# First batch norm: channel statistics taken from the PSUM sums, with the scale and bias folded into the moments afterwards

A Trainium2 kernel in raw Bass, reviewed for correctness before it was run.

## The reference

~~~python
import numpy as np
import jax
import jax.numpy as jnp
def _softmax(x, axis=-1):
    return jax.nn.softmax(x, axis=axis)
def _gelu(x):
    return jax.nn.gelu(x, approximate=True)
def _silu(x):
    return jax.nn.silu(x)
def _sigmoid(x):
    return jax.nn.sigmoid(x)
def _layernorm(x, axis=-1, eps=1e-05):
    m = jnp.mean(x, axis=axis, keepdims=True)
    v = jnp.var(x, axis=axis, keepdims=True)
    return (x - m) / jnp.sqrt(v + eps)
def _scatter_add(tgt, idx, src, axis=0):
    return tgt.at[idx].add(src)
def _segment_sum(src, seg, n):
    return jax.ops.segment_sum(src, seg, n)
kernel_name = 'mk_adj_resnorm_d2_adj_r2_01cb90'
def setup_inputs(seed: int=0):
    np.random.seed(seed)
    _w = jnp.asarray
    def _rec_inputs():
        import jax
        import jax.numpy as jnp
        _gk = jax.random.key(seed)
        x = -0.0003929 + 0.9999 * jax.random.normal(jax.random.fold_in(_gk, 1), (128, 128, 128), jnp.float32)
        _a = jax.random.bernoulli(jax.random.fold_in(_gk, 2), 0.125, (128, 128))
        _a = jnp.logical_or(_a, jnp.swapaxes(_a, -1, -2))
        _a = jnp.logical_or(_a, jnp.eye(128, dtype=bool))
        _af = _a.astype(jnp.float32)
        _af = _af * jax.random.uniform(jax.random.fold_in(_gk, 3), (128, 128), jnp.float32, 0.05, 1)
        adj = _af
        return (x, adj)
    x, adj = _rec_inputs()
    def _L0_gnn_setup():
        import jax, jax.numpy as jnp
        import numpy as np
        EPS = 1e-05
        def _batchnorm(x, gamma, beta):
            mu = jnp.mean(x, axis=0)
            var = jnp.var(x, axis=0)
            return (x - mu) * jax.lax.rsqrt(var + EPS) * gamma + beta
        key = jax.random.key(seed)
        ks = jax.random.split(key, 4)
        b, n, d, h, o = (32, 1024, 128, 256, 128)
        features = jax.random.normal(ks[0], (b, n, d), dtype=jnp.float32)
        A = jax.random.uniform(ks[1], (n, n), dtype=jnp.float32)
        lim1 = float(np.sqrt(6.0 / (d + h)))
        W1 = jax.random.uniform(ks[2], (h, d), minval=-lim1, maxval=lim1, dtype=jnp.float32)
        b1 = jnp.zeros((h,), jnp.float32)
        lim2 = float(np.sqrt(6.0 / (h + o)))
        W2 = jax.random.uniform(ks[3], (o, h), minval=-lim2, maxval=lim2, dtype=jnp.float32)
        b2 = jnp.zeros((o,), jnp.float32)
        g1 = jnp.ones((h,), jnp.float32)
        be1 = jnp.zeros((h,), jnp.float32)
        g2 = jnp.ones((o,), jnp.float32)
        be2 = jnp.zeros((o,), jnp.float32)
        return {'features': features, 'A': A, 'W1': W1, 'b1': b1, 'g1': g1, 'be1': be1, 'W2': W2, 'b2': b2, 'g2': g2, 'be2': be2}
    _L0_gnn_all = _L0_gnn_setup()
    _L0_gnn_in = {k: v for k, v in _L0_gnn_all.items() if k in ('W1', 'b1', 'g1', 'be1', 'W2', 'b2', 'g2', 'be2')}
    del _L0_gnn_all
    def _L1_gnn_setup():
        import jax, jax.numpy as jnp
        import numpy as np
        B, T, D, H = (64, 1024, 128, 128)
        MAX_SKIP = 4
        def _lstm_last(Wih, Whh, bih, bhh, xs):
            N, _, Hd = xs.shape
            bias = bih + bhh
            def step(carry, x_t):
                h, c = carry
                g = x_t @ Wih.T + h @ Whh.T + bias
                i, f, gg, o = jnp.split(g, 4, axis=-1)
                c = jax.nn.sigmoid(f) * c + jax.nn.sigmoid(i) * jnp.tanh(gg)
                h = jax.nn.sigmoid(o) * jnp.tanh(c)
                return ((h, c), None)
            init = (jnp.zeros((N, Hd), xs.dtype), jnp.zeros((N, Hd), xs.dtype))
            (h_last, _), _ = jax.lax.scan(step, init, jnp.swapaxes(xs, 0, 1))
            return h_last
        key = jax.random.key(seed)
        ks = jax.random.split(key, 8)
        s = 0.05
        x = jax.random.normal(ks[0], (B, T, D), jnp.float32)
        adj = jax.random.uniform(ks[1], (T, T), jnp.float32) / T
        Wg0 = jax.random.normal(ks[2], (D, H), jnp.float32) * s
        bg0 = jnp.zeros((H,), jnp.float32)
        Wg1 = jax.random.normal(ks[3], (H, H), jnp.float32) * s
        bg1 = jnp.zeros((H,), jnp.float32)
        Wih = jax.random.normal(ks[4], (MAX_SKIP, 4 * H, H), jnp.float32) * s
        Whh = jax.random.normal(ks[5], (MAX_SKIP, 4 * H, H), jnp.float32) * s
        bih = jax.random.normal(ks[6], (MAX_SKIP, 4 * H), jnp.float32) * s
        bhh = jax.random.normal(ks[7], (MAX_SKIP, 4 * H), jnp.float32) * s
        return dict(x=x, adj=adj, Wg0=Wg0, bg0=bg0, Wg1=Wg1, bg1=bg1, Wih=Wih, Whh=Whh, bih=bih, bhh=bhh)
    _L1_gnn_all = _L1_gnn_setup()
    _L1_gnn_in = {k: v for k, v in _L1_gnn_all.items() if k in ('Wg0', 'bg0', 'Wg1', 'bg1', 'Wih', 'Whh', 'bih', 'bhh')}
    del _L1_gnn_all
    return {'x': x, 'adj': adj, 'L0_gnn_W1': _L0_gnn_in['W1'], 'L0_gnn_b1': _L0_gnn_in['b1'], 'L0_gnn_g1': _L0_gnn_in['g1'], 'L0_gnn_be1': _L0_gnn_in['be1'], 'L0_gnn_W2': _L0_gnn_in['W2'], 'L0_gnn_b2': _L0_gnn_in['b2'], 'L0_gnn_g2': _L0_gnn_in['g2'], 'L0_gnn_be2': _L0_gnn_in['be2'], 'L1_gnn_Wg0': _L1_gnn_in['Wg0'], 'L1_gnn_bg0': _L1_gnn_in['bg0'], 'L1_gnn_Wg1': _L1_gnn_in['Wg1'], 'L1_gnn_bg1': _L1_gnn_in['bg1'], 'L1_gnn_Wih': _L1_gnn_in['Wih'], 'L1_gnn_Whh': _L1_gnn_in['Whh'], 'L1_gnn_bih': _L1_gnn_in['bih'], 'L1_gnn_bhh': _L1_gnn_in['bhh']}
def reference(x, adj, L0_gnn_W1, L0_gnn_b1, L0_gnn_g1, L0_gnn_be1, L0_gnn_W2, L0_gnn_b2, L0_gnn_g2, L0_gnn_be2, L1_gnn_Wg0, L1_gnn_bg0, L1_gnn_Wg1, L1_gnn_bg1, L1_gnn_Wih, L1_gnn_Whh, L1_gnn_bih, L1_gnn_bhh):
    import jax
    import jax.numpy as jnp
    def _L0_gnn_ref(features, A, W1, b1, g1, be1, W2, b2, g2, be2):
        import jax, jax.numpy as jnp
        import numpy as np
        EPS = 1e-05
        def _batchnorm(x, gamma, beta):
            mu = jnp.mean(x, axis=0)
            var = jnp.var(x, axis=0)
            return (x - mu) * jax.lax.rsqrt(var + EPS) * gamma + beta
        b, n, d = features.shape
        A_norm = A + jnp.eye(n, dtype=A.dtype)
        deg = jnp.sum(A_norm, axis=0) + jnp.sum(A_norm, axis=1) - jnp.diagonal(A_norm)
        dinv = jax.lax.rsqrt(deg)
        A_hat = A_norm * dinv[:, None] * dinv[None, :]
        agg = jnp.einsum('nm,bmd->bnd', A_hat, features)
        x = agg.reshape(-1, d)
        h = jax.nn.relu(_batchnorm(x @ W1.T + b1, g1, be1))
        out = h @ W2.T + b2
        out = _batchnorm(out, g2, be2)
        return out.reshape(b, n, -1)
    def _L1_gnn_ref(x, adj, Wg0, bg0, Wg1, bg1, Wih, Whh, bih, bhh):
        import jax, jax.numpy as jnp
        import numpy as np
        B, T, D, H = (64, 1024, 128, 128)
        MAX_SKIP = 4
        def _lstm_last(Wih, Whh, bih, bhh, xs):
            N, _, Hd = xs.shape
            bias = bih + bhh
            def step(carry, x_t):
                h, c = carry
                g = x_t @ Wih.T + h @ Whh.T + bias
                i, f, gg, o = jnp.split(g, 4, axis=-1)
                c = jax.nn.sigmoid(f) * c + jax.nn.sigmoid(i) * jnp.tanh(gg)
                h = jax.nn.sigmoid(o) * jnp.tanh(c)
                return ((h, c), None)
            init = (jnp.zeros((N, Hd), xs.dtype), jnp.zeros((N, Hd), xs.dtype))
            (h_last, _), _ = jax.lax.scan(step, init, jnp.swapaxes(xs, 0, 1))
            return h_last
        h = jax.nn.relu(jnp.einsum('ts,bsh->bth', adj, x @ Wg0 + bg0))
        h = jax.nn.relu(jnp.einsum('ts,bsh->bth', adj, h @ Wg1 + bg1))
        Bv, Tv, Hd = h.shape
        for p in range(1, MAX_SKIP + 1):
            nw = Tv // p
            wins = h[:, :nw * p, :].reshape(Bv * nw, p, Hd)
            last = _lstm_last(Wih[p - 1], Whh[p - 1], bih[p - 1], bhh[p - 1], wins)
            idx = jnp.arange(nw) * p + (p - 1)
            h = h.at[:, idx, :].set(last.reshape(Bv, nw, Hd))
        return h
    x = _layernorm(x + _L0_gnn_ref(x, adj, L0_gnn_W1, L0_gnn_b1, L0_gnn_g1, L0_gnn_be1, L0_gnn_W2, L0_gnn_b2, L0_gnn_g2, L0_gnn_be2), axis=-1)
    x = _layernorm(x + _L1_gnn_ref(x, adj, L1_gnn_Wg0, L1_gnn_bg0, L1_gnn_Wg1, L1_gnn_bg1, L1_gnn_Wih, L1_gnn_Whh, L1_gnn_bih, L1_gnn_bhh), axis=-1)
    return x
_drawn_inputs = setup_inputs
def setup_inputs(seed=0):
    import zlib
    import numpy as np
    out = dict(_drawn_inputs(seed))
    spreads = {'L0_gnn_b1': (0.0, 0.8),
     'L0_gnn_g1': (1.0, 0.2),
     'L0_gnn_be1': (0.0, 0.1),
     'L0_gnn_b2': (0.0, 0.8),
     'L0_gnn_g2': (1.0, 0.2),
     'L0_gnn_be2': (0.0, 0.1),
     'L1_gnn_bg0': (0.0, 0.1),
     'L1_gnn_bg1': (0.0, 0.1)}
    factors = {'L1_gnn_Whh': 7.666, 'L1_gnn_bih': 3.078, 'L1_gnn_bhh': 3.129}
    for name, (base, spread) in spreads.items():
        noise = np.random.default_rng([zlib.crc32(name.encode()), seed]).standard_normal(out[name].shape)
        drawn = base * np.exp(spread * noise) if base else spread * noise
        out[name] = jnp.asarray(drawn.astype(out[name].dtype))
    for name, factor in factors.items():
        out[name] = (out[name] * factor).astype(out[name].dtype)
    return out
~~~

## The kernel before

This version passed the check below.

Parts that the change does not touch are left out, as marked.

~~~python
from contextlib import ExitStack
from dataclasses import dataclass
import numpy as np
import concourse.bass as bass
from concourse import mybir
ALU = mybir.AluOpType
ACT = mybir.ActivationFunctionType
AX_X = mybir.AxisListType.X
F32 = mybir.dt.float32
F16 = mybir.dt.float16
P = 128
BANK = 512
CB = BANK // P
GB = 2 * CB
EPS = 1e-5
W_SCALE = 16.0
AGG_SCALE = 16.0
I, F, G, O = range(4)
T_TILE = 16
@dataclass(frozen=True)
class Unit:
    p: int
    tile: int
    s: int
    @property
    def first(self):
        return self.s == 0
    @property
    def last(self):
        return self.s == self.p - 1
    @property
    def kept(self):
        return self.p == 4 and self.last
    @property
    def windows(self):
        return min(CB, P // self.p - CB * self.tile)
    @property
    def cols(self):
        return BANK if self.p == 1 else self.windows * P
    @property
    def gates(self):
        return (G, I, O) if self.first else (G, I, F, O)
# ... lines 43 to 57 left out
N_EARLY, N_GROUPED = 2 * 16, 28
LATE = """
# ... lines 60 to 70 left out
def late_units():
    order = [Unit(*(int(k) for k in word.split("."))) for word in LATE.split()]
    done = {Unit(1, n, 0) for n in range(N_EARLY)}
    for u in order:
        needs = sources(u) + ([Unit(u.p, u.tile, u.s - 1)] if not u.first else
                              [Unit(u.p, u.tile - CELLS[u.p], u.p - 1)] if u.tile >= CELLS[u.p] else [])
        assert all(v in done for v in needs)
        done.add(u)
    assert len(done) == N_EARLY + 16 * 2 + 11 * 3 + 8 * 4
    return order
CELLS = {2: 3, 3: 3, 4: 4}
FILLS = [()] + [(2 * g, 2 * g + 1) for g in range(13)] + [(26,), (27,)]
UNITS = [Unit(1, n, 0) for n in range(N_EARLY)] + late_units()
NUMBER = {u: n for n, u in enumerate(UNITS)}
# ... lines 85 to 87 left out
EARLY_RING, LATE_RING = 3, 6
# ... lines 89 to 100 left out
LN_PIECES = [(0, 0, 4), (0, 4, 8)] + [(g, 0, 8) for g in range(1, 16)]
# ... lines 102 to 129 left out
TURNS, ADDS, MOMENTS = ln_slots()
def in_order(table):
    return [piece for n in sorted(table) for piece in table[n]]
TURN_ORDER, ADD_ORDER, MOMENT_ORDER = (in_order(t) for t in (TURNS, ADDS, MOMENTS))
TAIL = MOMENTS[len(UNITS) - 1]
N_TAIL = len(TAIL)
N_POOLED = len(MOMENT_ORDER) - N_TAIL
# ... lines 137 to 139 left out
def resnorm_gnn_kernel(nc, x, adj, W1, b1, g1, be1, W2, b2, g2, be2,
                       Wg0, bg0, Wg1, bg1, Wih, Whh, bih, bhh, out):
    B = x.shape[0]
    H1 = W1.shape[0] // P
    CHUNKS = B // CB
    GROUPS = B // GB
    GCOLS = GB * P
    PERIODS = Wih.shape[0]
    NG = 4 * PERIODS
    TILES = P // T_TILE
    assert x.shape[1:] == (P, P) and H1 == 2 and B == P and GROUPS == 16 and PERIODS == 4
    x_rows = x.rearrange("b n d -> n b d")
    x1_dram = nc.dram_tensor("x1_scratch", [B, P, P], F32, kind="Internal").ap()
    x1_rows = x1_dram.rearrange("b n d -> n b d")
    with ExitStack() as ctx:
        def sb(name, shape, dt=F32):
            return ctx.enter_context(nc.sbuf_tensor(name, shape, dt))
        def sem(name):
            return ctx.enter_context(nc.semaphore(name))
# ... lines 159 to 170 left out
        wg1_sb = sb("wg1_sb", [P, P])
        vec = sb("vec", [P, P])
        gate_bias = sb("gate_bias", [P, NG])
        small = sb("small", [P, 16])
# ... lines 175 to 178 left out
        whh = sb("whh", [P, 2, (NG - 4) * P], F16)
        st1 = sb("st1", [P, H1, CHUNKS, 6])
        st2 = sb("st2", [P, CHUNKS, 6])
        mean_var = sb("mean_var", [P, 3, 2])
        bn_scale = sb("bn_scale", [P, 3])
        bn_shift = sb("bn_shift", [P, 3])
        bn_rstd = sb("bn_rstd", [P, 3])
        store = sb("store", [P, H1, B * P])
        hist = store[:, 1, :].bitcast(F16).rearrange("p (s t b) -> p s t b", s=2, b=B)
        slots = store[:, 0, :].rearrange("p (k n) -> p k n", n=GCOLS)
        ring = sb("ring", [P, 6, GCOLS])
        x_in = ring[:, 0:2, :].rearrange("p k (j n) -> p (k j) n", n=BANK)
        aggT = ring[:, 2, :].bitcast(F16).rearrange("p (k s n) -> p k s n", k=2, s=2)
        res = [ring[:, k, :].rearrange("p (b n) -> p b n", b=GB) for k in range(4)]
# ... lines 193 to 202 left out
        for n, (p, k) in enumerate((p, k) for p, count in CELLS.items() for k in range(count)):
            cell_bufs[p, k] = slots[:, n // 2, n % 2 * BANK:(n % 2 + 1) * BANK]
            hid_bufs[p, k] = slots[:, 5 + n // 2, n % 2 * BANK:(n % 2 + 1) * BANK].bitcast(F16)\
                .rearrange("p (s n) -> p s n", s=2)
        work = sb("work", [P, 10, BANK])
        acts = work[:, 0:8, :].rearrange("p (k g) n -> p k g n", k=2)
        relu1 = [ring[:, k, :].rearrange("p (h n) -> p h n", h=H1) for k in (4, 5)] + \
            [work[:, k:k + H1, :] for k in (0, H1)]
        RELUS = 4
# ... lines 212 to 217 left out
        assert 2 * NG - 4 <= 28
        VB1, VG1, VBE1, VB2, VG2, VBE2, VIH, VHH, VBG0 = 0, 2, 4, 6, 7, 8, 9, 9 + NG, 9 + 2 * NG
        N_CONSTS = 8
        W_JOBS = (2 * NG - 4) // 4
        U1_BIAS_AT = 8
        W_BANK = (6, 7, 0, 1, 0, 1, 2)
        W_FIRST = 4
        W_LO_AT = [2 + 2 * job for job in range(W_FIRST)]
        W_LOAD_AT = [6 + 2 * job for job in range(W_JOBS)]
        act_warm = sb("act_warm", [P, 1])
        ln_stats = sb("ln_stats", [P, GB, 6])
        ln_mv = sb("ln_mv", [P, 2, 5, GB])
        end_stats = sb("end_stats", [P, 2, 4, CB, 6])
        end_mv = sb("end_mv", [P, TILES, 5, 4 * CB])
        ps = ctx.enter_context(nc.psum_tensor("ps", [P, 8, BANK], F32))
        OUT = (2, 3, 4, 5)
        U0, Z, H0, U1, GNN = (3, 4), (5, 6), (7, 3), (4, 5), (6, 7)
        TURN = 6
        ld_adj, ld_w12, ld_wg, ld_vec, ld_bg = (
            sem(f"ld_{n}") for n in ("adj", "w12", "wg", "vec", "bg"))
        ld_lstm = [sem(f"ld_lstm{job}") for job in range(W_JOBS)]
        consts_done, prep_pe, prep_dve, dinv_done = (
            sem(n) for n in ("consts_done", "prep_pe", "prep_dve", "dinv_done"))
        w_turned, w_hi_done, w_lo_done = sem("w_turned"), sem("w_hi_done"), sem("w_lo_done")
        x_loaded = [sem(f"x_loaded{k}") for k in range(4)]
        agg_summed, agg_hi_done, agg_lo_done = sem("agg_summed"), sem("agg_hi_done"), sem("agg_lo_done")
        chan_summed, chan_stored, chan_stats = sem("chan_summed"), sem("chan_stored"), sem("chan_stats")
        bn_moments, bn_rstd_done, bn_step, bn_ready, out_mean = (
            sem("bn_moments"), sem("bn_rstd_done"), sem("bn_step"), sem("bn_ready"), sem("out_mean"))
        relu_done, out_summed, out_stored, out_stats = (
            sem("relu_done"), sem("out_summed"), sem("out_stored"), sem("out_stats"))
        res_loaded = [sem(f"res_loaded{k}") for k in range(4)]
        x1_spilled = [sem(f"x1_spilled{k}") for k in range(4)]
        z_ready, z_turned, y_ready, y_stats, ln_var, ln_step, ln_rstd, x1_ready = (
            sem(n) for n in ("z_ready", "z_turned", "y_ready", "y_stats", "ln_var", "ln_step", "ln_rstd",
                             "x1_ready"))
        u0_summed, u0_copied = sem("u0_summed"), sem("u0_copied")
        h0_summed, h0_copied = sem("h0_summed"), sem("h0_copied")
        u1_summed, u1_copied = sem("u1_summed"), sem("u1_copied")
        gnn_summed, gnn_hi_done, gnn_lo_done = sem("gnn_summed"), sem("gnn_hi_done"), sem("gnn_lo_done")
        gate_summed, gate_done, cell_part, cell_done, tanh_done, hid_done, hi_done, lo_done = (
            sem(n) for n in ("gate_summed", "gate_done", "cell_part", "cell_done", "tanh_done", "hid_done",
                             "hi_done", "lo_done"))
        x1_loaded = [sem(f"x1_loaded{k}") for k in range(X1_RING)]
        h_turned, end_added, end_stats_done, end_step, end_var, end_rstd, end_scaled, tail_scaled = (
            sem(n) for n in ("h_turned", "end_added", "end_stats_done", "end_step", "end_var", "end_rstd",
                             "end_scaled", "tail_scaled"))
        out_written = [sem(f"out_written{k}") for k in range(X1_RING)]
        def split_weights(job):
            if job < PERIODS:
                return wih[:, :, job * BANK:(job + 1) * BANK]
            return whh[:, :, (job - PERIODS) * BANK:(job - PERIODS + 1) * BANK]
        def wait(eng, semaphore, count):
            if not isinstance(count, int) or count > 0:
                eng.wait_ge(semaphore, count)
        def columns(buffer, u):
            if u.blocked:
                return buffer[:, 0:BANK].rearrange("k (q t b) -> k t q b", q=4, b=CB)
            if u.p == 1:
                return buffer[:, 0:BANK].rearrange("k (t b) -> k t b", b=CB)
            return buffer[:, 0:u.cols].rearrange("k (w b) -> k w b", b=B)
        def gate_columns(buffer, u):
            if u.blocked:
                return buffer[:, 0:BANK].rearrange("k (g h n) -> k g h n", g=2, h=2)
            return columns(buffer, u)
        def unit_input(u, part):
# ... lines 284 to 305 left out
        def _(sp):
            sp.dma_start(adj_n[:], adj).then_inc(ld_adj, 16)
            def load_x(c, slot):
                wait(sp, agg_summed, c - 3)
                sp.dma_start(x_in[:, slot, :].rearrange("p (b d) -> p b d", b=CB),
                             x_rows[:, c * CB:(c + 1) * CB, :]).then_inc(x_loaded[slot], 16)
# ... lines 312 to 315 left out
            sp.wait_ge(consts_done, 1)
            for row, v in ((VB1, b1), (VG1, g1), (VBE1, be1), (VB2, b2), (VG2, g2), (VBE2, be2), (VBG0, bg0)):
                sp.dma_start(vec_rows[row:row + v.shape[0] // P, :],
                             v.rearrange("(r p) -> r p", p=P)).then_inc(ld_vec, 16)
# ... lines 320 to 335 left out
            def spill(g):
                sp.wait_ge(x1_ready, pieces_through(g))
                sp.dma_start(x1_rows[:, g * GB:(g + 1) * GB, :], res[g % 4]).then_inc(x1_spilled[g % 4], 16)
            sp.wait_ge(chan_summed, H1 * CHUNKS)
            for g in range(4):
                load_residual(g)
# ... lines 342 to 366 left out
                    .then_inc(out_written[tile % X1_RING], 16)
                if piece[1] == 3 and tile + X1_RING < TILES:
                    sp.wait_ge(out_written[tile % X1_RING], 32 * (tile // X1_RING + 1))
                    load_x1(tile + X1_RING)
            for k in range(X1_RING):
                sp.wait_ge(out_written[k], 32 * len(range(k, TILES, X1_RING)))
        @block.gpsimd
        def _(pool):
            nc.gpsimd.memset(vec_rows, 0.0).then_inc(consts_done, 1)
            nc.gpsimd.memset(ident[:], 0.0).then_inc(consts_done, 1)
            nc.gpsimd.memset(ident16[:], 0.0).then_inc(consts_done, 1)
            nc.gpsimd.memset(ones[:], 1.0).then_inc(consts_done, 1)
            nc.gpsimd.memset(minus_half[:], -0.5).then_inc(consts_done, 1)
            nc.gpsimd.memset(small[:], 0.0).then_inc(consts_done, 1)
            pool.wait_ge(consts_done, 6)
            for m in (ident, ident16):
                nc.gpsimd.affine_select(out=m[:], in_=m[:], compare_op=ALU.not_equal, fill=1.0, base=0,
                                        pattern=[[-1, P]], channel_multiplier=1).then_inc(consts_done, 1)
            pool.wait_ge(prep_dve, DEG_STEP)
            nc.gpsimd.tensor_tensor(small[:, 4:5], small[:, 3:4], minus_half[:, 0:1], ALU.pow)\
                .then_inc(dinv_done, 1)
            for k in range(H1 + 1):
                rstd = bn_rstd[:, k:k + 1]
                pool.wait_ge(bn_moments, k + 1)
                nc.gpsimd.tensor_scalar(rstd, mean_var[:, k, 1:2], EPS, 1.0, ALU.add, ALU.mult)\
                    .then_inc(bn_rstd_done, 1)
                pool.wait_ge(bn_rstd_done, 2 * k + 1)
                nc.gpsimd.tensor_tensor(rstd, rstd, minus_half[:, 0:1], ALU.pow).then_inc(bn_rstd_done, 1)
            for n, (g, b0, b1) in enumerate(LN_PIECES):
                mv = ln_mv[:, g % 2, :, :]
                pool.wait_ge(ln_var, n + 1)
                nc.gpsimd.tensor_tensor(mv[:, 4, b0:b1], mv[:, 3, b0:b1], minus_half[:, 0:b1 - b0], ALU.pow)\
                    .then_inc(ln_rstd, 1)
                if g == 0:
                    continue
                pool.wait_ge(ln_step, 4 * (n + 1))
                pool.wait_ge(ln_rstd, n + 1)
                if g == 1:
                    pool.wait_ge(x1_ready, n)
                for b in range(GB):
                    row = res[g % 4][:, b, :]
                    last = nc.gpsimd.tensor_scalar(row, row, mv[:, 1, b:b + 1], mv[:, 4, b:b + 1],
                                                   ALU.subtract, ALU.mult)
                last.then_inc(x1_ready, 1)
            for n, piece in enumerate(MOMENT_ORDER):
                tile, rows = piece[0], moment_rows(piece)
                cols = slice(rows.start * CB, rows.stop * CB)
                mv = end_mv[:, tile, :, :]
                pool.wait_ge(end_var, n + 1)
                nc.gpsimd.tensor_tensor(mv[:, 4, cols], mv[:, 3, cols], minus_half[:, 0:CB * len(rows)], ALU.pow)\
                    .then_inc(end_rstd, 1)
                if n >= N_POOLED:
# ... lines 419 to 421 left out
                for r in rows:
                    for m in range(CB):
                        row = x1_tile[tile % X1_RING][:, 4 * m + r, :]
                        k = r * CB + m
                        last = nc.gpsimd.tensor_scalar(row, row, mv[:, 1, k:k + 1], mv[:, 4, k:k + 1],
                                                       ALU.subtract, ALU.mult)
                last.then_inc(end_scaled, 1)
        @block.tensor
        def _(pe):
            pe.wait_ge(consts_done, N_CONSTS)
            pe.wait_ge(ld_adj, 16)
            nc.tensor.transpose(ps[:, 0, 0:P], adj_n[:], ident[:]).then_inc(prep_pe, 1)
            pe.wait_ge(ld_w12, 32)
            for j in range(4):
                last = nc.tensor.transpose(ps[:, 7, j * P:(j + 1) * P], w12_rows[:, j, :], ident[:])
            last.then_inc(prep_pe, 1)
            pe.wait_ge(prep_dve, SCALED_STEP)
            nc.tensor.transpose(ps[:, 4, 0:P], tmp_pp[:], ident[:]).then_inc(prep_pe, 1)
            def aggregate(c):
                pe.wait_ge(x_loaded[c % 4], 16 * (c // 4 + 1))
                wait(pe, agg_lo_done, c - 1)
                for b in range(CB):
                    last = nc.tensor.matmul(ps[:, c % 2, b * P:(b + 1) * P], x_in[:, c % 4, b * P:(b + 1) * P],
                                            ahatT[:], start=True, stop=True)
                last.then_inc(agg_summed, 1)
            def channels(c):
                pe.wait_ge(agg_hi_done, c + 1)
                wait(pe, chan_stored, H1 * (c - 1))
                acc = [ps[:, 2 + 2 * (c % 2) + h, :] for h in range(H1)]
                hi, lo = aggT[:, c % 2, 0, :], aggT[:, c % 2, 1, :]
                for h in range(H1):
                    cols = slice(h * P, (h + 1) * P)
                    nc.tensor.matmul(acc[h], w1T[:, 0, cols], hi, start=True, stop=False)
                    nc.tensor.matmul(acc[h], w1T[:, 1, cols], hi, start=False, stop=False)
                pe.wait_ge(agg_lo_done, c + 1)
                for h in range(H1):
                    nc.tensor.matmul(acc[h], w1T[:, 0, h * P:(h + 1) * P], lo, start=False, stop=True)\
                        .then_inc(chan_summed, 1)
            def turn_weights(job):
                pe.wait_ge(ld_lstm[job], 16)
                for j in range(4):
                    last = nc.tensor.transpose(ps[:, W_BANK[job], j * P:(j + 1) * P],
                                               lstm_rows[:, job * 4 + j, :], ident[:])
                last.then_inc(w_turned, 1)
            pe.wait_ge(prep_dve, AHAT_STEP)
            aggregate(0)
            pe.wait_ge(ld_vec, 9 * 16)
            nc.tensor.transpose(ps[:, 6, 0:P], vec_rows, ident[:]).then_inc(prep_pe, 1)
            nc.tensor.matmul(ps[:, 5, 0:P], ones[:], adjT[:], start=True, stop=True).then_inc(prep_pe, 1)
            pe.wait_ge(prep_dve, W1T_STEP)
            for c in range(CHUNKS):
                if c == 1:
                    pe.wait_ge(prep_dve, RS_STEP)
# ... lines 475 to 486 left out
            def second_layer(c):
                wait(pe, out_stored, c + 1 - len(OUT))
                for h in range(H1):
                    pe.wait_ge(relu_done, H1 * c + h + 1)
# ... lines 491 to 499 left out
            def lstm_unit(n):
# ... lines 501 to 510 left out
                def high_inputs(j):
                    wait(pe, gate_done, gate_before(GATE0[n] + j) + 1)
                    w_hi, w_lo = weights(wih, j)
                    nc.tensor.matmul(acc(j), w_hi, x_hi, start=True, stop=False)
# ... lines 515 to 553 left out
            def turn_z(g):
                for h in range(2):
                    pe.wait_ge(z_ready, 1 + h if g == 0 else g + 2)
                    wait(pe, y_ready, 2 * (g - 1) + h + 1)
                    if h == 0:
                        wait(pe, u1_copied, 2 * (g - 2))
                    else:
                        wait(pe, gnn_lo_done, 2 * (g - 3) + 1)
                    for b in range(CB):
                        last = nc.tensor.transpose(ps[:, Z[h], b * P:(b + 1) * P], z_slot(g)[:, h * CB + b, :],
                                                   ident[:])
                    last.then_inc(z_turned, 1)
            def mix_u0(g):
                for h in range(2):
                    pe.wait_ge(x1_ready, 1 + h if g == 0 else pieces_through(g))
                    wait(pe, h0_copied if h == 0 else u1_copied, 2 * g if h == 0 else 2 * g - 1)
                    for b in range(CB):
                        last = nc.tensor.matmul(ps[:, U0[h], b * P:(b + 1) * P], res[g % 4][:, h * CB + b, :],
                                                adjT[:], start=True, stop=True)
                    last.then_inc(u0_summed, 1)
            def layer_h0(g):
                for h in range(2):
                    pe.wait_ge(u0_copied, 2 * g + h + 1)
                    if h == 0:
                        wait(pe, gnn_lo_done, 2 * g)
                    nc.tensor.matmul(ps[:, H0[h], :], wg0_sb[:], z_slot(g)[:, h * CB:(h + 1) * CB, :].rearrange(
                        "p b n -> p (b n)"), start=True, stop=True).then_inc(h0_summed, 1)
            def layer_u1(g):
                for h in range(2):
                    pe.wait_ge(h0_copied, 2 * g + h + 1)
                    if h == 1:
                        wait(pe, y_ready, 2 * min(g + 2, GROUPS - 1) + 1)
                    for b in range(CB):
                        last = nc.tensor.matmul(ps[:, U1[h], b * P:(b + 1) * P], h0T[:, h * CB + b, :],
                                                wg1_sb[:], start=True, stop=True)
                    last.then_inc(u1_summed, 1)
            def mix_gnn(g):
                for h in range(2):
                    pe.wait_ge(u1_copied, 2 * g + h + 1)
                    if h == 0:
                        wait(pe, y_ready, 2 * min(g + 2, GROUPS - 1) + 2)
                    by_time = ps[:, GNN[h], :].rearrange("p (n b) -> p n b", b=CB)
                    for b in range(CB):
# ... lines 597 to 599 left out
            def turn_h(tile, r):
# ... lines 601 to 604 left out
                else:
                    pe.wait_ge(lo_done, halves_through(max(NUMBER[v] for v in sources(Unit(4, tile, 0)))))
                wait(pe, end_added, n - 1)
                for m in range(CB):
                    t = tile * T_TILE + 4 * m + r
# ... lines 610 to 640 left out
        def _(act):
            act.wait_ge(consts_done, 6)
            nc.scalar.activation(act_warm[:], ones[:, 0:1], ACT.Sigmoid)
            def agg_hi(c):
                act.wait_ge(agg_summed, c + 1)
                wait(act, chan_summed, H1 * (c - 1))
                nc.scalar.activation(aggT[:, c % 2, 0, :], ps[:, c % 2, :], ACT.Copy).then_inc(agg_hi_done, 1)
            def store_channels(c):
                for h in range(H1):
                    act.wait_ge(chan_summed, H1 * c + h + 1)
                    nc.scalar.activation(store[:, h, c * BANK:(c + 1) * BANK], ps[:, 2 + 2 * (c % 2) + h, :],
                                         ACT.Identity, bias=vec[:, VB1 + h:VB1 + h + 1],
                                         scale=1.0 / (AGG_SCALE * W_SCALE))\
                        .then_inc(chan_stored, 1)
            def weights_hi(job):
                act.wait_ge(w_turned, job + 1)
                nc.scalar.activation(split_weights(job)[:, 0, :], ps[:, W_BANK[job], :], ACT.Copy,
                                     scale=W_SCALE).then_inc(w_hi_done, 1)
            agg_hi(0)
            act.wait_ge(prep_dve, VEC_STEP)
# ... lines 661 to 666 left out
            def relu_chunk(c):
                wait(act, out_summed, c + 1 - RELUS)
                for h in range(H1):
                    if c == 0:
                        act.wait_ge(bn_ready, h + 1)
                    nc.scalar.activation(relu1[c % RELUS][:, h, :], store[:, h, c * BANK:(c + 1) * BANK], ACT.Relu,
                                         bias=bn_shift[:, h:h + 1], scale=bn_scale[:, h:h + 1])\
# ... lines 674 to 676 left out
            for job in range(W_FIRST, W_JOBS):
                weights_hi(job)
            act.wait_ge(bn_ready, H1 + 1)
            def gates(n, js=range(4)):
                u = UNITS[n]
# ... lines 682 to 705 left out
            def copy_u0(g, h):
                act.wait_ge(u0_summed, 2 * g + h + 1)
                nc.scalar.activation(slots[:, g, h * BANK:(h + 1) * BANK], ps[:, U0[h], :], ACT.Copy)\
                    .then_inc(u0_copied, 1)
            def hidden_hi(n):
# ... lines 711 to 713 left out
            def gnn_hi(g, h):
                act.wait_ge(gnn_summed, 2 * g + h + 1)
                nc.scalar.activation(gnn16(g)[:, 0, h, :], ps[:, GNN[h], :], ACT.Relu).then_inc(gnn_hi_done, 1)
            affine_z(0, slice(0, BANK))
            affine_z(0, slice(BANK, GCOLS))
            affine_z(1)
            affine_z(2)
# ... lines 721 to 743 left out
        def _(dve):
# ... lines 745 to 753 left out
            dve.wait_ge(ld_adj, 16)
            link(nc.vector.tensor_tensor(a_norm[:], adj_n[:], ident[:], ALU.add))
            step(nc.vector.reduce_sum(rsum, a_norm[:], AX_X))
            link(nc.vector.tensor_tensor(tmp_pp[:], a_norm[:], ident[:], ALU.mult))
            step(nc.vector.reduce_sum(diag, tmp_pp[:], AX_X))
            dve.wait_ge(prep_pe, 1)
            link(nc.vector.tensor_copy(adjT[:], ps[:, 0, 0:P]))
            link(nc.vector.tensor_tensor(tmp_pp[:], adjT[:], ident[:], ALU.add))
            link(nc.vector.reduce_sum(csum, tmp_pp[:], AX_X))
            link(nc.vector.tensor_tensor(deg, rsum, csum, ALU.add))
            link(nc.vector.tensor_tensor(deg, deg, diag, ALU.subtract))
            assert steps[0] == DEG_STEP
            dve.wait_ge(dinv_done, 1)
            link(nc.vector.tensor_scalar(tmp_pp[:], a_norm[:], dinv, None, ALU.mult))
            assert steps[0] == SCALED_STEP
            dve.wait_ge(prep_pe, 3)
            step(nc.vector.tensor_scalar(ahatT[:], ps[:, 4, 0:P], dinv, AGG_SCALE, ALU.mult, ALU.mult))
            assert steps[0] == AHAT_STEP
            link(nc.vector.tensor_scalar(w1T[:, 0, :], ps[:, 7, 0:H1 * P], W_SCALE, None, ALU.mult))
            step(nc.vector.scalar_tensor_tensor(w1T[:, 1, :], ps[:, 7, 0:H1 * P], W_SCALE, w1T[:, 0, :],
                                                ALU.mult, ALU.subtract))
            assert steps[0] == W1T_STEP
            def agg_lo(c):
                dve.wait_ge(agg_hi_done, c + 1)
                nc.vector.tensor_tensor(aggT[:, c % 2, 1, :], ps[:, c % 2, :], aggT[:, c % 2, 0, :], ALU.subtract)\
                    .then_inc(agg_lo_done, 1)
            dve.wait_ge(prep_pe, 4)
            step(nc.vector.tensor_copy(vec[:], ps[:, 6, 0:P]))
            assert steps[0] == VEC_STEP
            agg_lo(0)
            for h in range(H1):
                step(nc.vector.tensor_copy(w2T[:, h, :], ps[:, 7, (2 + h) * P:(3 + h) * P]))
            dve.wait_ge(prep_pe, 5)
            link(nc.vector.tensor_copy(row_sums[:], ps[:, 5, 0:P]))
            assert steps[0] == RS_STEP
            for b in range(CB):
                step(nc.vector.tensor_scalar(minus_c[:, b, :], row_sums[:], vec[:, VBG0:VBG0 + 1], -1.0,
                                             ALU.mult, ALU.mult))
            assert steps[0] == MINUS_C_STEP
            step(nc.vector.tensor_tensor(gate_bias[:], vec[:, VIH:VIH + NG], vec[:, VHH:VHH + NG], ALU.add))
            def u1_biases():
                dve.wait_ge(ld_bg, 16)
                dve.wait_ge(prep_pe, 6)
                for b in range(CB):
                    step(nc.vector.tensor_tensor(u1_bias[:, b, :], bg1_rows, ps[:, 6, 0:P], ALU.subtract))
                assert steps[0] == PREP_STEPS
            def channel_stats(c):
                for h in range(H1):
                    dve.wait_ge(chan_stored, H1 * c + h + 1)
                    nc.vector.bn_stats(st1[:, h, c, :], store[:, h, c * BANK:(c + 1) * BANK]).then_inc(chan_stats, 1)
            def weights_lo(job):
                dve.wait_ge(w_hi_done, job + 1)
                parts = split_weights(job)
                nc.vector.scalar_tensor_tensor(parts[:, 1, :], ps[:, W_BANK[job], :], W_SCALE, parts[:, 0, :],
                                               ALU.mult, ALU.subtract).then_inc(w_lo_done, 1)
            for c in range(CHUNKS):
                if c + 1 < CHUNKS:
                    agg_lo(c + 1)
                channel_stats(c)
                if c == U1_BIAS_AT:
                    u1_biases()
            def batch_norm(k, gamma, beta):
                cols = slice(k, k + 1)
                dve.wait_ge(bn_rstd_done, 2 * (k + 1))
                dve.wait_ge(bn_moments, k + 1)
                nc.vector.tensor_tensor(bn_scale[:, cols], vec[:, gamma:gamma + 1], bn_rstd[:, cols], ALU.mult)\
                    .then_inc(bn_step, 1)
                dve.wait_ge(bn_step, 2 * k + 1)
                nc.vector.tensor_tensor(bn_shift[:, cols], mean_var[:, k, 0:1], bn_scale[:, cols], ALU.mult)\
                    .then_inc(bn_step, 1)
                dve.wait_ge(bn_step, 2 * k + 2)
                nc.vector.tensor_tensor(bn_shift[:, cols], vec[:, beta:beta + 1], bn_shift[:, cols],
                                        ALU.subtract).then_inc(bn_ready, 1)
            dve.wait_ge(chan_stats, H1 * CHUNKS)
            for h in range(H1):
                nc.vector.bn_aggr(mean_var[:, h, :], st1[:, h, :, :].rearrange("p c s -> p (c s)"))\
                    .then_inc(bn_moments, 1)
            for h in range(H1):
                batch_norm(h, VG1 + h, VBE1 + h)
            def out_statistics(c):
                dve.wait_ge(out_summed, c + 1)
                nc.vector.bn_stats(st2[:, c, :], ps[:, OUT[c % 4], :]).then_inc(out_stats, 1)
            def store_out(c):
                nc.vector.tensor_scalar(store[:, 0, c * BANK:(c + 1) * BANK], ps[:, OUT[c % 4], :],
                                        vec[:, VB2:VB2 + 1], None, ALU.add).then_inc(out_stored, 1)
            for c in range(CHUNKS):
                out_statistics(c)
                if c == CHUNKS - 1:
                    dve.wait_ge(out_stats, CHUNKS)
                    nc.vector.bn_aggr(mean_var[:, H1, :], st2[:].rearrange("p c s -> p (c s)")).then_inc(bn_moments, 1)
                store_out(c)
                if c in W_LO_AT:
                    weights_lo(W_LO_AT.index(c))
            dve.wait_ge(bn_moments, H1 + 1)
            nc.vector.tensor_tensor(mean_var[:, H1, 0:1], mean_var[:, H1, 0:1], vec[:, VB2:VB2 + 1], ALU.add)\
                .then_inc(out_mean, 1)
            dve.wait_ge(out_mean, 1)
            batch_norm(H1, VG2, VBE2)
            for job in range(W_FIRST, W_JOBS - 1):
                weights_lo(job)
            def cell(n):
                u = UNITS[n]
                i, f, gg = (acts[:, n % 2, gate, 0:u.cols] for gate in (I, F, G))
                dve.wait_ge(gate_done, GATE0[n] + 2)
                if u.first:
                    nc.vector.tensor_tensor(unit_cell(n), i, gg, ALU.mult).then_inc(cell_done, 1)
                    return
                c = unit_cell(n)
                nc.vector.tensor_tensor(gg, i, gg, ALU.mult).then_inc(cell_part, 1)
                dve.wait_ge(gate_done, GATE0[n] + 3)
                nc.vector.tensor_tensor(c, f, c, ALU.mult).then_inc(cell_part, 1)
                dve.wait_ge(cell_part, 2 * PART0[n] + 2)
                nc.vector.tensor_tensor(c, gg, c, ALU.add).then_inc(cell_done, 1)
            def hidden(n):
                u = UNITS[n]
                hid = acts[:, n % 2, O, 0:u.cols]
                dve.wait_ge(gate_done, GATE0[n + 1])
                dve.wait_ge(tanh_done, n + 1)
                nc.vector.tensor_tensor(hid, hid, tanh_c[:, n % 2, 0:u.cols], ALU.mult).then_inc(hid_done, 1)
            def hidden_hi(n):
                u = UNITS[n]
# ... lines 875 to 881 left out
            def residual(g, h):
                dve.wait_ge(res_loaded[g % 4], 16 * (g // 4 + 1))
                dve.wait_ge(z_turned, 2 * g + h + 1)
                y = res[g % 4][:, h * CB:(h + 1) * CB, :].rearrange("p b n -> p (b n)")
                nc.vector.tensor_tensor(y, ps[:, Z[h], :], y, ALU.add).then_inc(y_ready, 1)
            def moments(stats, mv, steps, steps_before, var_done):
                (even, even_m2), (odd, odd_m2) = ((stats[:, :, k], stats[:, :, k + 1]) for k in (1, 4))
                diff, mean, m2, var = (mv[:, k, :] for k in range(4))
                nc.vector.tensor_tensor(diff, even, odd, ALU.subtract).then_inc(steps, 1)
                nc.vector.scalar_tensor_tensor(m2, even_m2, P * EPS, odd_m2, ALU.add, ALU.add).then_inc(steps, 1)
                dve.wait_ge(steps, steps_before + 1)
                nc.vector.scalar_tensor_tensor(mean, diff, -0.5, even, ALU.mult, ALU.add).then_inc(steps, 1)
                nc.vector.scalar_tensor_tensor(var, diff, 0.25, diff, ALU.mult, ALU.mult).then_inc(steps, 1)
                dve.wait_ge(steps, steps_before + 4)
                nc.vector.scalar_tensor_tensor(var, m2, 1.0 / P, var, ALU.mult, ALU.add).then_inc(var_done, 1)
            def x1_moments(n):
                g, b0, b1 = LN_PIECES[n]
                dve.wait_ge(y_ready, 2 * g + b1 // CB)
                for b in range(b0, b1):
                    nc.vector.bn_stats(ln_stats[:, b, :], res[g % 4][:, b, :]).then_inc(y_stats, 1)
                if g >= 2:
                    dve.wait_ge(x1_ready, pieces_through(g - 2))
                dve.wait_ge(y_stats, GB * g + b1)
                moments(ln_stats[:, b0:b1, :], ln_mv[:, g % 2, :, b0:b1], ln_step, 4 * n, ln_var)
            def x1_scale(n):
# ... lines 907 to 909 left out
                for b in range(b0, b1):
                    row = res[g % 4][:, b, :]
                    last = nc.vector.tensor_scalar(row, row, ln_mv[:, g % 2, 1, b:b + 1], ln_mv[:, g % 2, 4, b:b + 1],
                                                   ALU.subtract, ALU.mult)
                last.then_inc(x1_ready, 1)
            def relu_h0(g, h):
# ... lines 916 to 918 left out
            def bias_u1(g, h):
                dve.wait_ge(u1_summed, 2 * g + h + 1)
                nc.vector.tensor_tensor(u1[:, h * CB:(h + 1) * CB, :].rearrange("p b n -> p (b n)"), ps[:, U1[h], :],
                                        u1_bias[:].rearrange("p b n -> p (b n)"), ALU.add).then_inc(u1_copied, 1)
            def gnn_lo(g):
                for h in range(2):
# ... lines 925 to 928 left out
            def end_add(tile, r):
# ... lines 930 to 933 left out
                nc.vector.tensor_tensor(rows, ps[:, TURN + n % 2, :].rearrange("p (m d) -> p m d", m=CB), rows,
                                        ALU.add).then_inc(end_added, 1)
            def end_row_stats(tile, r):
                rows = x1_tile[tile % X1_RING].rearrange("p (m r) d -> p r m d", r=4)[:, r, :, :]
                dve.wait_ge(end_added, ADD_ORDER.index((tile, r)) + 1)
                for m in range(CB):
                    nc.vector.bn_stats(end_stats[:, tile % 2, r, m, :], rows[:, m, :]).then_inc(end_stats_done, 1)
            def end_moments(piece):
                n = MOMENT_ORDER.index(piece)
# ... lines 943 to 1021 left out
DEG_STEP = 9
SCALED_STEP = 10
AHAT_STEP = 11
W1T_STEP = 13
VEC_STEP = 14
RS_STEP = 17
MINUS_C_STEP = 21
PREP_STEPS = 26
_INS = ['x', 'adj', 'L0_gnn_W1', 'L0_gnn_b1', 'L0_gnn_g1', 'L0_gnn_be1', 'L0_gnn_W2', 'L0_gnn_b2',
        'L0_gnn_g2', 'L0_gnn_be2', 'L1_gnn_Wg0', 'L1_gnn_bg0', 'L1_gnn_Wg1', 'L1_gnn_bg1',
        'L1_gnn_Wih', 'L1_gnn_Whh', 'L1_gnn_bih', 'L1_gnn_bhh']
_OUTS = [((128, 128, 128), 'float32')]
def kernel(**inputs):
# ... lines 1035 to 1040 left out
    for name in _INS:
        a = _np.ascontiguousarray(inputs[name])
        arrays[f"in_{name}_dram"] = a
        args.append(nc.dram_tensor(f"in_{name}_dram", a.shape, _mybir.dt.from_np(a.dtype), kind="ExternalInput").ap())
    for i, (shape, dtype) in enumerate(_OUTS):
        dt = _mybir.dt.from_np(_np.dtype(dtype))
        args.append(nc.dram_tensor(f"out_{i}_dram", shape, dt, kind="ExternalOutput").ap())
# ... lines 1048 to 1052 left out
~~~

## The change

The first-layer channel statistics should no longer wait for ScalarE to scale, bias and store each chunk. VectorE runs `bn_stats` directly on the matmul sums in PSUM as soon as `chan_summed` arrives, while ScalarE stores the same chunk. The factor 1/256 and the bias `b1` are then applied to the aggregated mean, and the squared factor to the variance in GpSimd's rstd step. TensorE additionally waits on `chan_stats` before it reuses the banks.

~~~diff
--- before.py
+++ after.py
@@ -14,8 +14,9 @@
 GB = 2 * CB
 EPS = 1e-5
 W_SCALE = 16.0
 AGG_SCALE = 16.0
+STAT_SCALES = (1.0 / (AGG_SCALE * W_SCALE), 1.0 / (AGG_SCALE * W_SCALE), 1.0)
 I, F, G, O = range(4)
 T_TILE = 16
 @dataclass(frozen=True)
 class Unit:
@@ -241,10 +242,10 @@
         w_turned, w_hi_done, w_lo_done = sem("w_turned"), sem("w_hi_done"), sem("w_lo_done")
         x_loaded = [sem(f"x_loaded{k}") for k in range(4)]
         agg_summed, agg_hi_done, agg_lo_done = sem("agg_summed"), sem("agg_hi_done"), sem("agg_lo_done")
         chan_summed, chan_stored, chan_stats = sem("chan_summed"), sem("chan_stored"), sem("chan_stats")
-        bn_moments, bn_rstd_done, bn_step, bn_ready, out_mean = (
-            sem("bn_moments"), sem("bn_rstd_done"), sem("bn_step"), sem("bn_ready"), sem("out_mean"))
+        bn_moments, bn_rstd_done, bn_step, bn_ready, bn_mean = (
+            sem("bn_moments"), sem("bn_rstd_done"), sem("bn_step"), sem("bn_ready"), sem("bn_mean"))
         relu_done, out_summed, out_stored, out_stats = (
             sem("relu_done"), sem("out_summed"), sem("out_stored"), sem("out_stats"))
         res_loaded = [sem(f"res_loaded{k}") for k in range(4)]
         x1_spilled = [sem(f"x1_spilled{k}") for k in range(4)]
@@ -387,9 +388,9 @@
                 .then_inc(dinv_done, 1)
             for k in range(H1 + 1):
                 rstd = bn_rstd[:, k:k + 1]
                 pool.wait_ge(bn_moments, k + 1)
-                nc.gpsimd.tensor_scalar(rstd, mean_var[:, k, 1:2], EPS, 1.0, ALU.add, ALU.mult)\
+                nc.gpsimd.tensor_scalar(rstd, mean_var[:, k, 1:2], STAT_SCALES[k] ** 2, EPS, ALU.mult, ALU.add)\
                     .then_inc(bn_rstd_done, 1)
                 pool.wait_ge(bn_rstd_done, 2 * k + 1)
                 nc.gpsimd.tensor_tensor(rstd, rstd, minus_half[:, 0:1], ALU.pow).then_inc(bn_rstd_done, 1)
             for n, (g, b0, b1) in enumerate(LN_PIECES):
@@ -446,8 +447,9 @@
                 last.then_inc(agg_summed, 1)
             def channels(c):
                 pe.wait_ge(agg_hi_done, c + 1)
                 wait(pe, chan_stored, H1 * (c - 1))
+                wait(pe, chan_stats, H1 * (c - 1))
                 acc = [ps[:, 2 + 2 * (c % 2) + h, :] for h in range(H1)]
                 hi, lo = aggT[:, c % 2, 0, :], aggT[:, c % 2, 1, :]
                 for h in range(H1):
                     cols = slice(h * P, (h + 1) * P)
@@ -798,10 +800,10 @@
                     step(nc.vector.tensor_tensor(u1_bias[:, b, :], bg1_rows, ps[:, 6, 0:P], ALU.subtract))
                 assert steps[0] == PREP_STEPS
             def channel_stats(c):
                 for h in range(H1):
-                    dve.wait_ge(chan_stored, H1 * c + h + 1)
-                    nc.vector.bn_stats(st1[:, h, c, :], store[:, h, c * BANK:(c + 1) * BANK]).then_inc(chan_stats, 1)
+                    dve.wait_ge(chan_summed, H1 * c + h + 1)
+                    nc.vector.bn_stats(st1[:, h, c, :], ps[:, 2 + 2 * (c % 2) + h, :]).then_inc(chan_stats, 1)
             def weights_lo(job):
                 dve.wait_ge(w_hi_done, job + 1)
                 parts = split_weights(job)
                 nc.vector.scalar_tensor_tensor(parts[:, 1, :], ps[:, W_BANK[job], :], W_SCALE, parts[:, 0, :],
@@ -827,8 +829,13 @@
             dve.wait_ge(chan_stats, H1 * CHUNKS)
             for h in range(H1):
                 nc.vector.bn_aggr(mean_var[:, h, :], st1[:, h, :, :].rearrange("p c s -> p (c s)"))\
                     .then_inc(bn_moments, 1)
+            dve.wait_ge(bn_moments, H1)
+            for h in range(H1):
+                nc.vector.tensor_scalar(mean_var[:, h, 0:1], mean_var[:, h, 0:1], STAT_SCALES[h],
+                                        vec[:, VB1 + h:VB1 + h + 1], ALU.mult, ALU.add).then_inc(bn_mean, 1)
+            dve.wait_ge(bn_mean, H1)
             for h in range(H1):
                 batch_norm(h, VG1 + h, VBE1 + h)
             def out_statistics(c):
                 dve.wait_ge(out_summed, c + 1)
@@ -845,10 +852,10 @@
                 if c in W_LO_AT:
                     weights_lo(W_LO_AT.index(c))
             dve.wait_ge(bn_moments, H1 + 1)
             nc.vector.tensor_tensor(mean_var[:, H1, 0:1], mean_var[:, H1, 0:1], vec[:, VB2:VB2 + 1], ALU.add)\
-                .then_inc(out_mean, 1)
-            dve.wait_ge(out_mean, 1)
+                .then_inc(bn_mean, 1)
+            dve.wait_ge(bn_mean, H1 + 1)
             batch_norm(H1, VG2, VBE2)
             for job in range(W_FIRST, W_JOBS - 1):
                 weights_lo(job)
             def cell(n):
~~~

## The check

The check is the build for the chip, then a run in the instruction-level simulator with its race detector on. The run must end, and the outputs must be finite and agree with the reference within bounds. The ways it can end:

A. it passes
B. a data race: two accesses to the same memory (SBUF, PSUM or DRAM) that nothing orders, a PSUM bank conflict among them
C. a semaphore race: a wait that different increments can meet, or an increment or clear that is not ordered with a wait and can change what the wait sees
D. deadlock or hang: instructions wait on each other for ever, whether the build finds the cycle, the simulator stops, or the run times out
E. NaN or inf turns up in an output or on the way
F. wrong values: finite, but they differ from the reference by more than the check allows
G. a read of memory that was never written or still holds another tile's data, or an access out of bounds
H. the build refuses the kernel: no space, an operand or instruction that the hardware rules do not allow, or a check of the builder such as low-precision accumulation
I. the chip stops the program with an error

## The review, before the run

**PSUM banks 2 to 5, first-layer phase (least trust).** TensorE writes `ps[:, 2 + 2 * (c % 2) + h, :]` and increments `chan_summed`. That bank now has two readers.
- ScalarE's `store_channels(c)` waits `act.wait_ge(chan_summed, H1 * c + h + 1)` and reads the whole bank.
- VectorE's `channel_stats(c)` now waits `dve.wait_ge(chan_summed, H1 * c + h + 1)` and reads the same whole bank.

Both waits are met by the same increment, and no semaphore runs between the two readers. The old wait on `chan_stored` put VectorE after ScalarE and moved its read to SBUF.

For c=0, h=0 both engines may start on bank 2 on value 1. Each streams 512 fp32 columns on all four quadrants, roughly half a microsecond, so overlap is likely in many of the 64 pairs. The Trainium skill's "PSUM — Partial Sum Buffer" says two engines on one bank and quadrant collide even when both only read, with an error and wrong data.

Elsewhere the visible code never does this. `agg_lo` waits `agg_hi_done`, `weights_lo` waits `w_hi_done`, and `out_statistics` and `store_out` share VectorE. The open question is whether the detector counts read against read.

**Bank reuse by TensorE.** `channels(c)` waits for `H1 * (c - 1)` on both `chan_stored` and `chan_stats`. For c=2 that is 2, so both halves of chunk 0 have been read by both engines. Safe.

**Banks 2 to 5 reused as `OUT`.** `second_layer` waits `relu_done`. The relus follow every `store_channels` in ScalarE's order, and `bn_ready` follows every `chan_stats`. Safe.

**`store` read by relu.** `bn_ready` used to imply every `chan_stored`; now, through TensorE, it implies those of chunks 0 to 29.
- `channels(31)` waited for `chan_stored` 60, which covers chunks 0 to 29.
- `relu_chunk(30)` and `relu_chunk(31)` wait for `out_summed` 27 and 28. Those follow `relu_done` increments from ScalarE instructions later than `store_channels(31)`.
- Completion order within one engine, which the `last.then_inc` idiom already relies on, closes this.

**Deadlock.** VectorE does `agg_lo(c + 1)` and then `channel_stats(c)`. `channels(c)` already needs `agg_lo(c)`, which follows `channel_stats(c - 2)` in VectorE's order. The new TensorE wait therefore adds no cycle. `u1_biases` at c=8 comes after `channel_stats(8)`.

**Semaphore counts.**
- `bn_moments` reaches 2 before `wait_ge(bn_moments, H1)` and 3 later.
- `bn_mean` gets two increments, waited as 2, then a third, waited as 3. All come from VectorE.
- The rename adds no semaphore.

**`mean_var`.** VectorE rewrites element 0 while GpSimd reads element 1. The bytes are disjoint, and the old `out_mean` step did the same. `batch_norm` reads the mean after `wait_ge(bn_mean, H1)`. Safe.

**Numerics.**
- The raw sums are 256 times the value. Mean/256 + b1 is the stored mean, and var/65536 + EPS is the stored variance plus EPS.
- `STAT_SCALES[2]` is 1.0, so the second norm is unchanged.
- Both scales are powers of two, so precision holds.

**Operands.** `bn_stats` on a 512-column PSUM bank already occurs in `out_statistics`. The new `tensor_scalar` takes an immediate and then a [P, 1] scalar, both ordinary operands. `vec` is ready: VectorE wrote it under `VEC_STEP` long before.

**Uninitialised reads.** `st1` is fully written for 2 × 32 chunks before `bn_aggr`, behind `wait_ge(chan_stats, H1 * CHUNKS)`.

Everything but the unordered pair of readers is closed.

Chances: A 0.40, B 0.53, C 0.01, D 0.01, E 0.01, F 0.01, G 0.01, H 0.01, I 0.01

Forecast: B

## The result

The version failed with a data race.

~~~text
PsumBankConflict: PSUM bank conflict (core 0): Activation READ(ps) and the earlier DVE READ(ps) both use PSUM bank 2, partitions 0-31, and nothing orders them: the earlier instruction is DVE instruction #25 and engine Activation is only synchronized with DVE instructions through #15. Two engines may not access one 2048-byte PSUM bank within the same 32-partition quadrant at the same time, reads included and whether or not their bytes overlap (here partitions 0-127 on DVE and 0-127 on Activation): the bank is one single-ported RAM per partition and the hardware does not arbitrate. On trn2 the NEFF runs to completion and NRT reports TRAINIUM_NC_ERROR_TYPE_PSUM_COLLISION (NRT_EXEC_COMPLETED_WITH_ERR, code 1004), a colliding read can return corrupted data and a colliding Activation or DVE write is mostly dropped; measured for every pairing of a PE write, an Activation read or write and a DVE read or write in one block, clean across quadrants and across banks. Order the two with a semaphore wait, or put them on different banks. (neuron-cc's scheduler fences such pairs, in a pass concourse does not run; Tile serializes the accesses to each PSUM bank.)
Prior Instruction I-7254 : DVE BNStats wait:S[chan_summed]>=1 out=[dt.float32@st1_set:[[384, 128], [1, 6]]] in=[dt.float32@ps_set+1024:[[4096, 128], [1, 512]]]  update:S[chan_stats]++1
Current Instruction I-5398 : ACT Activation wait:S[chan_summed]>=1 out=[dt.float32@store_set:[[32768, 128], [1, 512]]] in=[dt.float32@ps_set+1024:[[4096, 128], [1, 512]], dt.float32@vec_set:[[128, 128], [1, 1]], 0.00390625, 0] func=ActivationFunctionType.Identity  update:S[chan_stored]++1
~~~

## Why

**The fault.** Two changed lines in `channel_stats` cause it:

`dve.wait_ge(chan_summed, H1 * c + h + 1)`
`nc.vector.bn_stats(st1[:, h, c, :], ps[:, 2 + 2 * (c % 2) + h, :])`

ScalarE's `store_channels` already waits `act.wait_ge(chan_summed, H1 * c + h + 1)` and reads the same `ps[:, 2 + 2 * (c % 2) + h, :]`. One TensorE increment releases both readers of one bank, and nothing holds either back for the other.

**The message, decoded.** Both inputs are `ps_set+1024` with 512 columns. 1024 fp32 elements is two banks of 512, so this is bank 2. Both wait for `chan_summed` at 1, and the outputs start at the first element of `st1` and of `store`. The pair is therefore c=0, h=0. The immediate 0.00390625 is 1/256, the scale of `store_channels`.

**The numbers #15 and #25.** Count the visible VectorE instructions, starting at 1 and leaving out waits:
- The prep steps up to `VEC_STEP` are 1 to 14.
- `agg_lo(0)` is 15.
- Two `w2T` copies are 16 and 17, `row_sums` is 18, four `minus_c` steps are 19 to 22, and `gate_bias` is 23.
- `agg_lo(1)` is 24, and the first `bn_stats` is 25.

ScalarE knows VectorE through 15 because `channels(0)` passes `pe.wait_ge(agg_lo_done, c + 1)` before it increments `chan_summed`. Nothing carries instruction 25 to ScalarE before its store.

In the other direction, `agg_lo(1)` waits for `agg_hi_done` at 2, which is a ScalarE-to-VectorE link just before `bn_stats`. It would order the pair if ScalarE issued `store_channels(0)` before `agg_hi(1)`. Those loop lines are left out. Since the tool found no order, this link does not cover the store.

Before the change, `dve.wait_ge(chan_stored, H1 * c + h + 1)` made VectorE follow ScalarE, and the statistics read `store` in SBUF.

**What the other lines do.** `wait(pe, chan_stats, H1 * (c - 1))` protects the bank from TensorE's next write. It is needed while VectorE reads PSUM, but it orders neither reader against the other. `STAT_SCALES`, the `bn_mean` rename, the mean correction and the rstd change play no part.

**Smallest repair (not run).** No repair is shown. Keep the PSUM read and put the wait back to `dve.wait_ge(chan_stored, H1 * c + h + 1)`. ScalarE's read of each bank then completes before VectorE's starts. That removes the overlap itself and does not merely silence the check. The version before had this wait in the same place, and TensorE already waits for `chan_stored` of the same chunks, so no new cycle is visible. The next ScalarE read of that bank, at c+2, follows TensorE's wait on `chan_stats`.

The cost is that VectorE again waits for ScalarE, which is most of what the change meant to avoid. Reading `store` again with the old formulas is the form that passed the check.

**Not settled.** The run stopped at the first pair. It shows nothing about later conflicts, the changed numerics or the final values.

## On a chip

Yes, it can do harm on a chip: when the two reads overlap, the hardware does not arbitrate, colliding readers mostly get wrong data, and the run can end with status 1004 (near the edge of an overlap, wrong data was measured even without the error). This rests on the Trainium skill's "PSUM — Partial Sum Buffer", which reports ScalarE-read with VectorE-read among the measured collisions, and on the tool message. How often these reads would overlap in this kernel was not measured.

## The review in hindsight

The review was right. The deciding step was to set the two waits side by side and see that "Both waits are met by the same increment", then to apply the rule that reads against reads also collide. It named bank 2 and c=0, h=0, which is the pair the tool reported.

One step was thinner than it reads: "no semaphore runs between the two readers" was stated without following the indirect path. In the VectorE loop `agg_lo(c + 1)` comes directly before `channel_stats(c)`, and it waits on ScalarE's `agg_hi_done`. Had ScalarE issued `store_channels(c)` before `agg_hi(c + 1)`, that wait would have ordered the two reads of every chunk but the last. The ScalarE loop is left out, so the print alone leaves that order open for those chunks. The last chunk has no `agg_lo(c + 1)` in front of its statistics, so its reads are unordered whatever that order is, and the review's conclusion holds without the missing lines. The doubt it did list was whether the detector counts read against read, and the message answers that with "reads included".

## What to carry to other kernels

When a consumer is moved from an SBUF copy back to the PSUM source, list every engine that touches that bank and quadrant, readers included, and find the semaphore that orders each pair. Two waits met by the same producer increment order both engines after the producer and say nothing about each other. Follow indirect chains through neighbouring instructions in both directions before calling a pair ordered or unordered. A new wait on the next writer protects the data from being overwritten, but it does not keep two readers apart.
